# A change to a kernel

A Trainium2 kernel in raw Bass. Each change is traced through the code before it is run; then its result is given, and at the end why.

## The inputs

From the reference program:

~~~python
kernel_name = 'mk_flamingo_gated_d1_seqx_r8_226d17'
~~~

The reference program's inputs, by name, type and shape:

~~~text
x: float32 [32, 128, 128]
ctx_1024: float32 [32, 77, 128]
g_xattn: float32 [1]
g_ffn: float32 [1]
L0_xattn_W: float32 [128, 256]
L0_xattn_b: float32 [128]
L0_xattn_gamma: float32 [128]
L0_xattn_beta: float32 [128]
L0_ffn_gate_w: float32 [128, 8]
L0_ffn_w_gate: float32 [8, 128, 256]
L0_ffn_w_up: float32 [8, 128, 256]
L0_ffn_w_down: float32 [8, 256, 128]
L0_ffn_ws_gate: float32 [128, 256]
L0_ffn_ws_up: float32 [128, 256]
L0_ffn_ws_down: float32 [256, 128]
~~~

## The kernel

This version passes the check below.

~~~python
from contextlib import ExitStack
import concourse.bass as bass
from concourse import mybir
ALU = mybir.AluOpType
ACT = mybir.ActivationFunctionType
AX = mybir.AxisListType
F32 = mybir.dt.float32
F16 = mybir.dt.float16
P = 128
LN_EPS = 1e-5
TOPK_EPS = 1e-20
ACT_SCALE = 64.0
W_SCALE = 64.0
HID_SCALE = 4.0
def flamingo_gated_layer(nc, x, ctx_kv, g_xattn, g_ffn, W, b, gamma, beta,
                         gate_w, w_gate, w_up, w_down, ws_gate, ws_up, ws_down, out):
    B, S, H = x.shape
    V = ctx_kv.shape[1]
    E, _, D = w_gate.shape
    assert S == P and H == P and D == 2 * P
    T = 4
    G = B // T
    TH = T * H
    TV = T * V
    NE = E + 1
    C = D // P
    UNITS = C * NE
    NBUF = 3
    UBUF = 3
    HBUF = 6
    LAG = 2
    SQUARE_SCALE = (H * ACT_SCALE ** 2) ** -0.5
    assert NE % NBUF == 0 and UNITS % UBUF == 0 and UNITS % HBUF == 0
    with ExitStack() as stack:
        def sb(name, shape, dt=F32):
            return stack.enter_context(nc.sbuf_tensor(name, shape, dt))
        def ps(name, shape):
            return stack.enter_context(nc.psum_tensor(name, shape, F32))
        def sem(name):
            return stack.enter_context(nc.semaphore(name))
        ident = sb("ident", [P, P])
        w_rows = sb("w_rows", [P, 2 * H])
        w_ctx_T = sb("w_ctx_T", [P, H])
        w_qry_T = sb("w_qry_T", [P, H])
        gain = sb("gain", [P, TH])
        shift = sb("shift", [P, TH])
        g_raw = sb("g_raw", [P, 2])
        g_tanh = sb("g_tanh", [P, 2])
        ffn_gain = sb("ffn_gain", [P, 1])
        first_code = sb("first_code", [P, T, E])
        w_f32 = sb("w_f32", [P, NE, 3, D])
        w_hi = sb("w_hi", [P, NE, 3, D], F16)
        w_lo = sb("w_lo", [P, NE, 3, D], F16)
        gw_f32 = sb("gw_f32", [P, E])
        gw_hi = sb("gw_hi", [P, E], F16)
        gw_lo = sb("gw_lo", [P, E], F16)
        x_all = sb("x_all", [P, B * H])
        expd = sb("expd", [P, B * V])
        expd_sum = sb("expd_sum", [P, B])
        query_W = sb("query_W", [P, B * H])
        ctxW = sb("ctxW", [V + 1, B * H])
        hT_hi = sb("hT_hi", [P, B * S], F16)
        hT_lo = sb("hT_lo", [P, B * S], F16)
        stats = sb("stats", [P, 2 * T, 6])
        mean2 = sb("mean2", [P, 2 * T])
        mean = sb("mean", [P, T])
        sum_h = sb("sum_h", [P, T])
        neg_mean_h = sb("neg_mean_h", [P, T])
        neg_mean_sq = sb("neg_mean_sq", [P, T])
        mean_square_h = sb("mean_square_h", [P, T])
        scaled_eps = sb("scaled_eps", [P, T])
        mean_x = sb("mean_x", [P, B])
        half_diff = sb("half_diff", [P, 2 * T])
        sq_sum = sb("sq_sum", [P, 2 * T])
        var_x = sb("var_x", [P, B])
        rstd_x = sb("rstd_x", [P, B])
        var_eps = sb("var_eps", [P, T])
        var_eps_h = sb("var_eps_h", [P, T])
        rstd = sb("rstd", [P, T])
        rstd_h = sb("rstd_h", [P, T])
        bias_h = sb("bias_h", [P, T])
        minus_half = sb("minus_half", [P, 2 * T])
        ctx_in = sb("ctx_in", [V, 2, T, H])
        xn = sb("xn", [P, 2, TH])
        qT = sb("qT", [P, 2, TH])
        cT = sb("cT", [P, 2, TV])
        neg_max = sb("neg_max", [P, T])
        attn = sb("attn", [P, T, V])
        attn_rec = sb("attn_rec", [P, B])
        attnT = sb("attnT", [V + 1, TH])
        proj = sb("proj", [P, TH])
        xs = sb("xs", [P, TH])
        x1 = sb("x1", [P, TH])
        hn = sb("hn", [P, TH])
        logit = sb("logit", [P, T, E])
        top = sb("top", [P, T])
        code = sb("code", [P, T, E])
        best = sb("best", [P, T])
        one1 = sb("one1", [P, T, E])
        logit2 = sb("logit2", [P, T, E])
        one2 = sb("one2", [P, T, E])
        picked = sb("picked", [P, T, E])
        below_top = sb("below_top", [P, T, E])
        euler = sb("euler", [P, E])
        expo = sb("expo", [P, T, E])
        chosen = sb("chosen", [P, T, E])
        sum_all = sb("sum_all", [P, T])
        sum_two = sb("sum_two", [P, T])
        weight = sb("weight", [P, T, E])
        silu = sb("silu", [P, UBUF, TH])
        hid = sb("hid", [P, HBUF, TH])
        hid_hi = sb("hid_hi", [P, NBUF, C, TH], F16)
        hid_lo = sb("hid_lo", [P, NBUF, C, TH], F16)
        gate_ps = [ps(f"gate_ps{c}", [P, TH]) for c in range(C)]
        up_ps = [ps(f"up_ps{c}", [P, TH]) for c in range(C)]
        y_ps = [ps(f"y_ps{i}", [P, TH]) for i in range(2)]
        bank_a = ps("bank_a", [P, 512])
        bank_b = ps("bank_b", [P, 512])
        attn_bank = [gate_ps[1], bank_a]
        proj_bank = [up_ps[1], bank_b]
        score_ps, ctxW_ps, query_ps, w_T_ps = y_ps[0], y_ps[1], gate_ps[0], up_ps[0]
        x_starts = [0, T] + list(range(2 * T, B, 2 * T))
        x_parts = list(zip(x_starts, x_starts[1:] + [B]))
        x_in = [sem(f"x_in{i}") for i in range(len(x_parts))]
        ctx_landed = [sem(f"ctx_landed{i}") for i in range(2)]
        w_rows_in = sem("w_rows_in")
        small_in = sem("small_in")
        N_SMALL = 6
        w_chunks = [(0, 1), (1, 4), (4, 6), (6, NE)]
        DVE_LOW = 6
        w_in = [sem(f"w_in{i}") for i in range(len(w_chunks))]
        ident_ready = sem("ident_ready")
        consts_ready = sem("consts_ready")
        tanh_ready = sem("tanh_ready")
        gain_ready = sem("gain_ready")
        w_scaled = sem("w_scaled")
        w_hi_ready = sem("w_hi_ready")
        w_lo_dve = sem("w_lo_dve")
        w_lo_pool = sem("w_lo_pool")
        gw_hi_ready = sem("gw_hi_ready")
        gw_ready = sem("gw_ready")
        dve_step = sem("dve_step")
        pool_step = sem("pool_step")
        var_x_ready = sem("var_x_ready")
        rstd_x_ready = sem("rstd_x_ready")
        xn_ready = sem("xn_ready")
        xT_in_ps = sem("xT_in_ps")
        ctxT_in_ps = sem("ctxT_in_ps")
        qT_ready = sem("qT_ready")
        cT_ready = sem("cT_ready")
        score_in_ps = sem("score_in_ps")
        query_in_ps = sem("query_in_ps")
        ctxW_in_ps = sem("ctxW_in_ps")
        max_ready = sem("max_ready")
        exp_ready = sem("exp_ready")
        query_ready = sem("query_ready")
        ctxW_ready = sem("ctxW_ready")
        rec_ready = sem("rec_ready")
        attn_ready = sem("attn_ready")
        attnT_in_ps = sem("attnT_in_ps")
        attnT_ready = sem("attnT_ready")
        proj_in_ps = sem("proj_in_ps")
        var_ready = sem("var_ready")
        rstd_ready = sem("rstd_ready")
        xs_ready = sem("xs_ready")
        x1_ready = sem("x1_ready")
        neg_mean_h_ready = sem("neg_mean_h_ready")
        mean_square_h_ready = sem("mean_square_h_ready")
        var_h_ready = sem("var_h_ready")
        rstd_h_ready = sem("rstd_h_ready")
        bias_h_ready = sem("bias_h_ready")
        hn_ready = sem("hn_ready")
        hT_in_ps = sem("hT_in_ps")
        hT_hi_ready = sem("hT_hi_ready")
        hT_lo_ready = sem("hT_lo_ready")
        logit_in_ps = sem("logit_in_ps")
        logit_read = sem("logit_read")
        below_ready = sem("below_ready")
        expo_ready = sem("expo_ready")
        gate_in_ps = sem("gate_in_ps")
        up_in_ps = sem("up_in_ps")
        silu_ready = sem("silu_ready")
        hid_ready = sem("hid_ready")
        hid_hi_ready = sem("hid_hi_ready")
        hid_lo_ready = sem("hid_lo_ready")
        y_in_ps = sem("y_in_ps")
        y_added = sem("y_added")
        stored = sem("stored")
        x_d = x.rearrange("b p h -> p b h")
        out_d = out.rearrange("b p h -> p b h")
        ctx_d = ctx_kv.rearrange("b v h -> v b h")
        w_f32_flat = w_f32[:, :, :, :].rearrange("p e a d -> p (e a d)")
        w_lo_flat = w_lo[:, :, :, :].rearrange("p e a d -> p (e a d)")
        w_hi_flat = w_hi[:, :, :, :].rearrange("p e a d -> p (e a d)")
        PEELED = 4
        N_PAIRS = (G - PEELED) // 2
        assert G == PEELED + 2 * N_PAIRS
        x_v = x_all[:, :].rearrange("p (b h) -> p b h", h=H)
        block = stack.enter_context(nc.Block())
        def is_first(a):
            return isinstance(a, int) and a == 0
        def tile_cols(t, n=H):
            return slice(t * n, (t + 1) * n)
        def parts(t, e):
            return w_hi[:, e, t, :], w_lo[:, e, t, :]
        @block.sync
        def _(sp):
            def load_x(n):
                lo, hi = x_parts[n]
                sp.dma_start(x_v[:, lo:hi, :], x_d[:, lo:hi, :]).then_inc(x_in[n], 16)
            def load_weights(n):
                lo, hi = w_chunks[n]
                if lo == 0:
                    loads = ((0, ws_gate), (1, ws_up), (2, ws_down.rearrange("(p c) h -> p (c h)", c=C)))
                    for part, src in loads:
                        sp.dma_start(w_f32[:, 0, part, :], src).then_inc(w_in[n], 16)
                    return
                loads = ((0, w_gate, "e h d -> h e d"), (1, w_up, "e h d -> h e d"),
                         (2, w_down, "e (p c) h -> p e (c h)"))
                for part, src, order in loads:
                    sizes = {"c": C} if part == 2 else {}
                    sp.dma_start(w_f32[:, lo:hi, part, :],
                                 src[lo - 1:hi - 1].rearrange(order, **sizes)).then_inc(w_in[n], 16)
            def load_ctx(a, buf):
                sp.dma_start(ctx_in[:, buf, :, :], ctx_d[:, bass.ds(a * T, T), :]).then_inc(ctx_landed[buf], 16)
            load_x(0)
            load_ctx(0, 0)
            load_x(1)
            load_ctx(1, 1)
            for n in range(2, len(x_parts)):
                load_x(n)
            load_weights(0)
            load_weights(1)
            def load_ctx_pair(pair):
                for buf in range(2):
                    sp.wait_ge(ctxT_in_ps, 2 * pair + buf - 1)
                    load_ctx(2 * pair + buf, buf)
            load_ctx_pair(1)
            load_weights(2)
            with sp.Fori(2, G // 2) as pair:
                load_ctx_pair(pair)
            load_weights(3)
            def store(g):
                sp.wait_ge(y_added, 1 + NE * (g + 1))
                sp.dma_start(out_d[:, bass.ts(g, T), :], x_v[:, bass.ts(g, T), :]).then_inc(stored, 16)
            with sp.Fori(0, G) as g:
                store(g)
            sp.wait_ge(stored, 16 * G)
        @block.gpsimd
        def _(pool):
            pool.memset(ident[:, :], 0.0).then_inc(pool_step, 1)
            pool.memset(minus_half[:, :], -0.5).then_inc(consts_ready, 1)
            pool.wait_ge(pool_step, 1)
            pool.affine_select(out=ident[:, :], in_=ident[:, :], compare_op=ALU.not_equal, fill=1.0,
                               base=0, pattern=[[-1, P]], channel_multiplier=1).then_inc(ident_ready, 1)
            pool.wait_ge(consts_ready, 1)
            def rstd_x_pow(n):
                lo, hi = x_parts[n]
                pool.wait_ge(var_x_ready, n + 1)
                pool.tensor_tensor(rstd_x[:, lo:hi], var_x[:, lo:hi], minus_half[:, 0:hi - lo],
                                   ALU.pow).then_inc(rstd_x_ready, 1)
            def rstd_proj(a):
                pool.wait_ge(var_ready, a + 1)
                pool.tensor_tensor(rstd[:, :], var_eps[:, :], minus_half[:, 0:T], ALU.pow).then_inc(rstd_ready, 1)
            def rstd_x1(a):
                pool.wait_ge(mean_square_h_ready, a + 1)
                pool.tensor_tensor(var_eps_h[:, :], mean_square_h[:, :], scaled_eps[:, :],
                                   ALU.add).then_inc(var_h_ready, 1)
                pool.wait_ge(var_h_ready, a + 1)
                pool.tensor_tensor(rstd_h[:, :], var_eps_h[:, :], minus_half[:, 0:T], ALU.pow).then_inc(rstd_h_ready, 1)
                pool.wait_ge(rstd_h_ready, a + 1)
                pool.tensor_tensor(bias_h[:, :], neg_mean_h[:, :], rstd_h[:, :], ALU.mult).then_inc(bias_h_ready, 1)
            def shifted(a):
                if not is_first(a):
                    pool.wait_ge(x1_ready, a)
                pool.tensor_tensor(xs[:, :], x_all[:, bass.ts(a, TH)], shift[:, :], ALU.add).then_inc(xs_ready, 1)
            def route_exp(a, t):
                pool.wait_ge(below_ready, a + 1)
                pool.tensor_tensor(expo[:, t, :], euler[:, :], below_top[:, t, :], ALU.pow).then_inc(expo_ready, 1)
            def hid_low(g, k, c):
                s = NE * g + k
                u = C * s + c
                pool.wait_ge(hid_hi_ready, u + 1)
                pool.tensor_tensor(hid_lo[:, k % NBUF, c, :], hid[:, (C * k + c) % HBUF, :],
                                   hid_hi[:, k % NBUF, c, :], ALU.subtract).then_inc(hid_lo_ready, 1)
            def weight_high(e):
                pool.tensor_scalar(w_hi[:, e, :, :].rearrange("p a d -> p (a d)"),
                                   w_f32[:, e, :, :].rearrange("p a d -> p (a d)"),
                                   W_SCALE, 1.0, ALU.mult, ALU.mult).then_inc(w_hi_ready, 1)
            def weight_low(e):
                flat = w_f32[:, e, :, :].rearrange("p a d -> p (a d)")
                pool.tensor_scalar(flat, flat, W_SCALE, 1.0, ALU.mult, ALU.mult).then_inc(w_scaled, 1)
                pool.wait_ge(w_scaled, e - DVE_LOW + 1)
                pool.tensor_tensor(w_lo[:, e, :, :].rearrange("p a d -> p (a d)"), flat,
                                   w_hi[:, e, :, :].rearrange("p a d -> p (a d)"),
                                   ALU.subtract).then_inc(w_lo_pool, 1)
            rstd_x_pow(0)
            rstd_x_pow(1)
            pool.memset(attnT[:, :], 1.0).then_inc(consts_ready, 1)
            pool.memset(scaled_eps[:, :], LN_EPS / ACT_SCALE ** 2).then_inc(consts_ready, 1)
            for e in range(E):
                last = pool.memset(first_code[:, :, e:e + 1], float(E - e))
            last.then_inc(consts_ready, 1)
            pool.memset(euler[:, :], 2.718281828459045).then_inc(consts_ready, 1)
            rstd_x_pow(2)
            pool.wait_ge(tanh_ready, 1)
            for v in (gain, shift):
                pool.tensor_scalar(v[:, :], v[:, :], g_tanh[:, 0:1], 1.0, ALU.mult, ALU.mult).then_inc(gain_ready, 1)
            pool.tensor_scalar(ffn_gain[:, :], g_tanh[:, 1:2], 1.0 / (HID_SCALE * W_SCALE), 1.0,
                               ALU.mult, ALU.mult).then_inc(gain_ready, 1)
            for n in range(len(w_chunks)):
                pool.wait_ge(w_in[n], 48)
                for e in range(*w_chunks[n]):
                    weight_high(e)
                    if e == 0:
                        rstd_x_pow(3)
                    if e == 1:
                        rstd_x_pow(4)
                    if e == 2:
                        rstd_proj(0)
                        pool.wait_ge(consts_ready, 5)
                        pool.wait_ge(gain_ready, 3)
                        shifted(0)
                    if e == 5:
                        rstd_x1(0)
                    if e >= DVE_LOW:
                        pool.wait_ge(w_hi_ready, e + 1)
                        weight_low(e)
            hid_low(0, 0, 0)
            route_exp(0, 0)
            hid_low(0, 0, 1)
            route_exp(0, 1)
            hid_low(0, 1, 0)
            route_exp(0, 2)
            def body(g, last=False):
                for k in range(LAG, NE if last else NE + LAG):
                    if not last and k == 6:
                        rstd_x1(g + 1)
                    hid_low(g, k - 1, 1)
                    if k == 2:
                        route_exp(g, 3)
                    if not last:
                        if k == 10:
                            route_exp(g + 1, 1)
                    hid_low(g, k, 0)
                    if not last:
                        if k == 3:
                            shifted(g + 1)
                        if k == 4:
                            rstd_proj(g + 1)
                        if k == 9:
                            route_exp(g + 1, 0)
                        if k == 10:
                            route_exp(g + 1, 2)
                if last:
                    hid_low(g, NE - 1, 1)
            with pool.Fori(0, G - 1) as g:
                body(g)
            body(G - 1, last=True)
        @block.scalar
        def _(act):
            act.dma_start(w_rows[:, :], W).then_inc(w_rows_in, 16)
            act.dma_start(g_raw[:, 0:1], g_xattn.partition_broadcast(P)).then_inc(small_in, 16)
            act.dma_start(g_raw[:, 1:2], g_ffn.partition_broadcast(P)).then_inc(small_in, 16)
            act.dma_start(gw_f32[:, :], gate_w).then_inc(small_in, 16)
            for dst, src in ((gain, gamma), (shift, beta)):
                act.dma_start(dst[:, :].rearrange("p (t h) -> p t h", h=H),
                              src.unsqueeze(0).unsqueeze(0).to_broadcast([P, T, H])).then_inc(small_in, 16)
            act.dma_start(ctxW[V:V + 1, :].rearrange("o (b h) -> o b h", h=H),
                          b.unsqueeze(0).unsqueeze(0).to_broadcast([1, B, H])).then_inc(small_in, 16)
            def evac_qT(a, buf):
                act.wait_ge(xT_in_ps, a + 1)
                if not (isinstance(a, int) and a < 2):
                    act.wait_ge(query_in_ps, a - 1)
                act.copy(qT[:, buf, :], bank_a[:, :]).then_inc(qT_ready, 1)
            def evac_cT(a, buf):
                act.wait_ge(ctxT_in_ps, a + 1)
                if not (isinstance(a, int) and a < 2):
                    act.wait_ge(ctxW_in_ps, a - 1)
                act.copy(cT[:, buf, :], bank_b[:, 0:TV]).then_inc(cT_ready, 1)
            def softmax_exp(a):
                act.wait_ge(max_ready, a + 1)
                for t in range(T):
                    ins = act.activation(expd[:, bass.ds(a * TV + t * V, V)], score_ps[:, tile_cols(t, V)],
                                         ACT.Exp, bias=neg_max[:, t:t + 1],
                                         accum_out=expd_sum[:, bass.ds(a * T + t, 1)])
                ins.then_inc(exp_ready, 1)
            def evac_query(a):
                act.wait_ge(query_in_ps, a + 1)
                act.copy(query_W[:, bass.ts(a, TH)], query_ps[:, :]).then_inc(query_ready, 1)
            def evac_ctxW(a):
                act.wait_ge(ctxW_in_ps, a + 1)
                act.copy(ctxW[0:V, bass.ts(a, TH)], ctxW_ps[0:V, :]).then_inc(ctxW_ready, 1)
            def attn_div(a):
                if is_first(a):
                    act.wait_ge(rec_ready, 1)
                else:
                    act.wait_ge(attnT_in_ps, a)
                for t in range(T):
                    ins = act.mul(attn[:, t, :], expd[:, bass.ds(a * TV + t * V, V)],
                                  attn_rec[:, bass.ds(a * T + t, 1)])
                ins.then_inc(attn_ready, 1)
            def evac_attnT(a):
                act.wait_ge(attnT_in_ps, a + 1)
                if is_first(a):
                    act.wait_ge(consts_ready, 5)
                else:
                    act.wait_ge(proj_in_ps, a)
                act.copy(attnT[0:V, :], attn_bank[not is_first(a)][0:V, :]).then_inc(attnT_ready, 1)
            def squares_x1(a):
                act.wait_ge(neg_mean_h_ready, a + 1)
                if not is_first(a):
                    act.wait_ge(hT_in_ps, a)
                for t in range(T):
                    ins = act.activation(hn[:, tile_cols(t)], x1[:, tile_cols(t)], ACT.Square,
                                         scale=SQUARE_SCALE, bias=neg_mean_sq[:, t:t + 1], accum_out=mean_square_h[:, t:t + 1])
                ins.then_inc(mean_square_h_ready, 1)
            def norm_x1(a, half):
                act.wait_ge(bias_h_ready, a + 1)
                for t in range(half * T // 2, (half + 1) * T // 2):
                    ins = act.activation(hn[:, tile_cols(t)], x1[:, tile_cols(t)], ACT.Identity,
                                         scale=rstd_h[:, t:t + 1], bias=bias_h[:, t:t + 1])
                ins.then_inc(hn_ready, 1)
            def hT_high(a):
                act.wait_ge(hT_in_ps, a + 1)
                act.copy(hT_hi[:, bass.ts(a, TH)], attn_bank[not is_first(a)][:, :]).then_inc(hT_hi_ready, 1)
            def silu_unit(g, k, c):
                u = C * (NE * g + k) + c
                b = (C * k + c) % UBUF
                act.wait_ge(gate_in_ps, u + 1)
                if not isinstance(u, int) or u >= UBUF:
                    act.wait_ge(hid_ready, u - UBUF + 1)
                act.activation(silu[:, b, :], gate_ps[c][:, :], ACT.Silu,
                               scale=1.0 / (ACT_SCALE * W_SCALE)).then_inc(silu_ready, 1)
            def hid_high(g, k, c):
                s = NE * g + k
                u = C * s + c
                act.wait_ge(hid_ready, u + 1)
                act.wait_ge(y_in_ps, 1 + NE * g + max(k - NBUF + 1, 0))
                act.copy(hid_hi[:, k % NBUF, c, :], hid[:, (C * k + c) % HBUF, :]).then_inc(hid_hi_ready, 1)
            evac_qT(0, 0)
            evac_cT(0, 0)
            evac_qT(1, 1)
            evac_cT(1, 1)
            act.wait_ge(small_in, 16 * N_SMALL)
            act.activation(g_tanh[:, :], g_raw[:, :], ACT.Tanh).then_inc(tanh_ready, 1)
            act.mul(gw_hi[:, :], gw_f32[:, :], W_SCALE).then_inc(gw_hi_ready, 1)
            softmax_exp(0)
            attn_div(0)
            evac_query(0)
            evac_ctxW(0)
            evac_qT(2, 0)
            evac_cT(2, 0)
            evac_attnT(0)
            softmax_exp(1)
            evac_query(1)
            evac_ctxW(1)
            evac_qT(3, 1)
            evac_cT(3, 1)
            softmax_exp(2)
            evac_query(2)
            evac_ctxW(2)
            evac_qT(4, 0)
            evac_cT(4, 0)
            softmax_exp(3)
            evac_query(3)
            evac_ctxW(3)
            evac_qT(5, 1)
            evac_cT(5, 1)
            softmax_exp(4)
            evac_query(4)
            evac_ctxW(4)
            evac_qT(6, 0)
            evac_cT(6, 0)
            softmax_exp(5)
            evac_query(5)
            squares_x1(0)
            evac_ctxW(5)
            evac_qT(7, 1)
            evac_cT(7, 1)
            softmax_exp(6)
            norm_x1(0, 0)
            norm_x1(0, 1)
            evac_query(6)
            evac_ctxW(6)
            softmax_exp(7)
            hT_high(0)
            evac_query(7)
            evac_ctxW(7)
            act.wait_ge(rec_ready, 2)
            silu_unit(0, 0, 0)
            silu_unit(0, 0, 1)
            hid_high(0, 0, 0)
            silu_unit(0, 1, 0)
            hid_high(0, 0, 1)
            silu_unit(0, 1, 1)
            hid_high(0, 1, 0)
            def body(g, last=False):
                for k in range(LAG, NE if last else NE + LAG):
                    if not last and k == 8:
                        hT_high(g + 1)
                    if not last and k == 2:
                        attn_div(g + 1)
                    silu_unit(g, k, 0)
                    hid_high(g, k - 1, 1)
                    if not last and k == 7:
                        norm_x1(g + 1, 1)
                    silu_unit(g, k, 1)
                    hid_high(g, k, 0)
                    if not last:
                        if k == 5:
                            squares_x1(g + 1)
                        if k == 6:
                            norm_x1(g + 1, 0)
                        if k == 2:
                            evac_attnT(g + 1)
                if last:
                    hid_high(g, NE - 1, 1)
            with act.Fori(0, G - 1) as g:
                body(g)
            body(G - 1, last=True)
        @block.vector
        def _(dve):
            chain = {"base": 0, "n": 0}
            def link(ins):
                chain["n"] += 1
                ins.then_inc(dve_step, 1)
                dve.wait_ge(dve_step, chain["base"] + chain["n"])
            def norm_stats(src, n, mean, var, var_sem):
                for t in range(n):
                    ins = dve.bn_stats(stats[:, t, :], src(t))
                link(ins)
                m_even, m_odd = stats[:, 0:n, 1], stats[:, 0:n, 4]
                m2, diff, sq = mean2[:, 0:n], half_diff[:, 0:n], sq_sum[:, 0:n]
                dve.tensor_tensor(m2, m_even, m_odd, ALU.add)
                dve.tensor_tensor(diff, m_even, m_odd, ALU.subtract)
                link(dve.tensor_tensor(sq, stats[:, 0:n, 2], stats[:, 0:n, 5], ALU.add))
                dve.tensor_scalar(mean, m2, 0.5, None, ALU.mult)
                link(dve.tensor_tensor(diff, diff, diff, ALU.mult))
                link(dve.scalar_tensor_tensor(out=sq, in0=diff, scalar=H / 4, in1=sq,
                                              op0=ALU.mult, op1=ALU.add))
                dve.tensor_scalar(var, sq, 1.0 / H, LN_EPS, ALU.mult, ALU.add).then_inc(var_sem, 1)
            def x_tile(a):
                return lambda t: x_all[:, bass.ds(a * TH + t * H, H)]
            def row_max(a):
                dve.wait_ge(score_in_ps, a + 1)
                if not is_first(a):
                    dve.wait_ge(exp_ready, a)
                dve.tensor_reduce(neg_max[:, :], score_ps[:, 0:TV].rearrange("p (t v) -> p t v", v=V),
                                  AX.X, ALU.max, negate=True).then_inc(max_ready, 1)
            def proj_tile(t):
                return proj[:, tile_cols(t)]
            def x1_tile(t):
                return x1[:, tile_cols(t)]
            def whole_proj(a):
                dve.wait_ge(proj_in_ps, a + 1)
                link(dve.tensor_tensor(proj[:, :], proj_bank[not is_first(a)][:, :], query_W[:, bass.ts(a, TH)], ALU.add))
            def stats_proj():
                norm_stats(proj_tile, T, mean[:, :], var_eps[:, :], var_ready)
            def gain_proj(a):
                for t in range(T):
                    ins = dve.scalar_tensor_tensor(out=proj_tile(t), in0=proj_tile(t), scalar=mean[:, t:t + 1],
                                                   in1=gain[:, tile_cols(t)], op0=ALU.subtract, op1=ALU.mult)
                link(ins)
            def residual(a):
                dve.wait_ge(rstd_ready, a + 1)
                dve.wait_ge(xs_ready, a + 1)
                if not is_first(a):
                    dve.wait_ge(hn_ready, 2 * a)
                for t in range(T):
                    ins = dve.scalar_tensor_tensor(out=x1_tile(t), in0=proj_tile(t), scalar=rstd[:, t:t + 1],
                                                   in1=xs[:, tile_cols(t)], op0=ALU.mult, op1=ALU.add,
                                                   accum_out=sum_h[:, t:t + 1])
                ins.then_inc(x1_ready, 1)
                dve.wait_ge(x1_ready, a + 1)
                dve.tensor_scalar(neg_mean_sq[:, :], sum_h[:, :], -SQUARE_SCALE / H, None, ALU.mult)
                dve.tensor_scalar(neg_mean_h[:, :], sum_h[:, :], -1.0 / H, None, ALU.mult).then_inc(neg_mean_h_ready, 1)
            def hT_low(a):
                dve.wait_ge(hT_hi_ready, a + 1)
                cols = bass.ts(a, TH)
                dve.tensor_tensor(hT_lo[:, cols], attn_bank[not is_first(a)][:, :], hT_hi[:, cols],
                                  ALU.subtract).then_inc(hT_lo_ready, 1)
            def over(v):
                return v[:, :].unsqueeze(2).to_broadcast([P, T, E])
            def route_pick_first(a):
                dve.wait_ge(logit_in_ps, a + 1)
                dve.tensor_scalar(logit[:, :, :],
                                  proj_bank[not is_first(a)][:, 0:T * E].rearrange("p (t e) -> p t e", e=E),
                                  1.0 / (ACT_SCALE * W_SCALE), None, ALU.mult).then_inc(logit_read, 1)
                dve.wait_ge(logit_read, a + 1)
                link(dve.tensor_reduce(top[:, :], logit[:, :, :], AX.X, ALU.max))
                dve.tensor_tensor(below_top[:, :, :], logit[:, :, :], over(top),
                                  ALU.subtract).then_inc(below_ready, 1)
                link(dve.tensor_tensor(code[:, :, :], logit[:, :, :], over(top), ALU.is_ge))
                link(dve.tensor_tensor(code[:, :, :], code[:, :, :], first_code[:, :, :], ALU.mult))
                link(dve.tensor_reduce(best[:, :], code[:, :, :], AX.X, ALU.max))
                link(dve.tensor_tensor(one1[:, :, :], first_code[:, :, :], over(best), ALU.is_equal))
            def route_pick_second():
                link(dve.scalar_tensor_tensor(out=logit2[:, :, :], in0=one1[:, :, :], scalar=-1e30,
                                              in1=logit[:, :, :], op0=ALU.mult, op1=ALU.add))
                link(dve.tensor_reduce(top[:, :], logit2[:, :, :], AX.X, ALU.max))
                link(dve.tensor_tensor(code[:, :, :], logit2[:, :, :], over(top), ALU.is_ge))
                link(dve.tensor_tensor(code[:, :, :], code[:, :, :], first_code[:, :, :], ALU.mult))
                link(dve.tensor_reduce(best[:, :], code[:, :, :], AX.X, ALU.max))
                link(dve.tensor_tensor(one2[:, :, :], first_code[:, :, :], over(best), ALU.is_equal))
                link(dve.tensor_tensor(picked[:, :, :], one1[:, :, :], one2[:, :, :], ALU.add))
            def route_weights(a):
                dve.wait_ge(expo_ready, T * (a + 1))
                dve.tensor_reduce(sum_all[:, :], expo[:, :, :], AX.X, ALU.add)
                link(dve.tensor_tensor(chosen[:, :, :], expo[:, :, :], picked[:, :, :], ALU.mult))
                link(dve.tensor_reduce(sum_two[:, :], chosen[:, :, :], AX.X, ALU.add))
                link(dve.scalar_tensor_tensor(out=sum_two[:, :], in0=sum_all[:, :], scalar=TOPK_EPS,
                                              in1=sum_two[:, :], op0=ALU.mult, op1=ALU.add))
                link(dve.reciprocal(sum_two[:, :], sum_two[:, :]))
                link(dve.tensor_scalar(sum_two[:, :], sum_two[:, :], ffn_gain[:, 0:1], None, ALU.mult))
                link(dve.tensor_tensor(weight[:, :, :], chosen[:, :, :], over(sum_two), ALU.mult))
            def hid_unit(g, k, c):
                u = C * (NE * g + k) + c
                b = (C * k + c) % UBUF
                dve.wait_ge(up_in_ps, u + 1)
                dve.wait_ge(silu_ready, u + 1)
                if not isinstance(u, int) or u >= HBUF:
                    dve.wait_ge(y_in_ps, 1 + NE * g + k - HBUF // C + 1)
                dve.scalar_tensor_tensor(out=hid[:, (C * k + c) % HBUF, :], in0=up_ps[c][:, :],
                                         scalar=HID_SCALE / (ACT_SCALE * W_SCALE), in1=silu[:, b, :],
                                         op0=ALU.mult, op1=ALU.mult).then_inc(hid_ready, 1)
            def add_y(g, k):
                s = NE * g + k
                dve.wait_ge(y_in_ps, 1 + s + 1)
                dve.wait_ge(y_added, 1 + s)
                if k == 0:
                    ins = dve.scalar_tensor_tensor(out=x_all[:, bass.ts(g, TH)], in0=y_ps[0][:, :],
                                                   scalar=ffn_gain[:, 0:1], in1=x1[:, :], op0=ALU.mult, op1=ALU.add)
                else:
                    for t in range(T):
                        xt = x_tile(g)(t)
                        ins = dve.scalar_tensor_tensor(out=xt, in0=y_ps[k % 2][:, tile_cols(t)],
                                                       scalar=weight[:, t, k - 1:k], in1=xt,
                                                       op0=ALU.mult, op1=ALU.add)
                ins.then_inc(y_added, 1)
            def column(v, a):
                return lambda t: v[:, bass.ds(a * T + t, 1)]
            def norm_x(a, buf):
                if not (isinstance(a, int) and a < 2):
                    dve.wait_ge(xT_in_ps, a - 1)
                for t in range(T):
                    ins = dve.tensor_scalar(xn[:, buf, tile_cols(t)], x_tile(a)(t), column(mean_x, a)(t),
                                            column(rstd_x, a)(t), ALU.subtract, ALU.mult)
                ins.then_inc(xn_ready, 1)
            def stats_x(n):
                lo, hi = x_parts[n]
                dve.wait_ge(x_in[n], 16)
                norm_stats(x_tile(lo // T), hi - lo, mean_x[:, lo:hi], var_x[:, lo:hi],
                           var_x_ready)
            def attn_reciprocals(lo, hi):
                dve.wait_ge(exp_ready, hi)
                cols = slice(lo * T, hi * T)
                dve.reciprocal(attn_rec[:, cols], expd_sum[:, cols]).then_inc(rec_ready, 1)
            def weight_low(e):
                dve.wait_ge(w_hi_ready, e + 1)
                cols = bass.ts(e, 3 * D)
                dve.scalar_tensor_tensor(out=w_lo_flat[:, cols], in0=w_f32_flat[:, cols], scalar=W_SCALE,
                                         in1=w_hi_flat[:, cols], op0=ALU.mult, op1=ALU.subtract).then_inc(w_lo_dve, 1)
            stats_x(0)
            stats_x(1)
            dve.wait_ge(rstd_x_ready, 1)
            norm_x(0, 0)
            dve.wait_ge(y_in_ps, 1)
            dve.tensor_copy(w_ctx_T[:, :], w_T_ps[:, 0:H])
            dve.tensor_copy(w_qry_T[:, :], w_T_ps[:, H:2 * H]).then_inc(y_added, 1)
            dve.wait_ge(rstd_x_ready, 2)
            norm_x(1, 1)
            stats_x(2)
            row_max(0)
            dve.wait_ge(rstd_x_ready, 3)
            norm_x(2, 0)
            attn_reciprocals(0, 1)
            stats_x(3)
            row_max(1)
            norm_x(3, 1)
            dve.wait_ge(rstd_x_ready, 4)
            norm_x(4, 0)
            whole_proj(0)
            row_max(2)
            stats_x(4)
            row_max(3)
            norm_x(5, 1)
            stats_proj()
            row_max(4)
            dve.wait_ge(rstd_x_ready, 5)
            norm_x(6, 0)
            dve.wait_ge(gain_ready, 3)
            gain_proj(0)
            row_max(5)
            residual(0)
            norm_x(7, 1)
            weight_low(0)
            row_max(6)
            weight_low(1)
            row_max(7)
            for e in range(2, 4):
                weight_low(e)
            hT_low(0)
            attn_reciprocals(1, G)
            dve.wait_ge(gw_hi_ready, 1)
            dve.scalar_tensor_tensor(out=gw_lo[:, :], in0=gw_f32[:, :], scalar=W_SCALE, in1=gw_hi[:, :],
                                     op0=ALU.mult, op1=ALU.subtract).then_inc(gw_ready, 1)
            route_pick_first(0)
            route_pick_second()
            for e in range(4, DVE_LOW):
                weight_low(e)
            for k in range(LAG):
                for c in range(C):
                    hid_unit(0, k, c)
            def body(g, last=False):
                for k in range(LAG, NE + LAG):
                    if k < NE or not last:
                        hid_unit(g, k, 0)
                    if k == 3:
                        route_weights(g)
                    if not last:
                        if k == 4:
                            stats_proj()
                        if k == 5:
                            residual(g + 1)
                        if k == 8:
                            hT_low(g + 1)
                        if k == 9:
                            route_pick_first(g + 1)
                        if k == 10:
                            route_pick_second()
                    if k < NE or not last:
                        hid_unit(g, k, 1)
                    if not last:
                        if k == 3:
                            whole_proj(g + 1)
                        if k == 4:
                            gain_proj(g + 1)
                    add_y(g, k - LAG)
            before = chain["n"]
            per_body = 24
            with dve.Fori(0, G - 1) as g:
                chain["base"], chain["n"] = before + g * per_body, 0
                body(g)
                assert chain["n"] == per_body, chain["n"]
            chain["base"], chain["n"] = before + (G - 1) * per_body, 0
            body(G - 1, last=True)
        @block.tensor
        def _(pe):
            def transpose_in(a, buf, landed):
                pe.wait_ge(xn_ready, a + 1)
                if not is_first(a):
                    pe.wait_ge(qT_ready, a)
                for t in range(T):
                    ins = pe.transpose(bank_a[:, tile_cols(t)], xn[:, buf, tile_cols(t)], ident[:, :])
                ins.then_inc(xT_in_ps, 1)
                pe.wait_ge(ctx_landed[buf], 16 * landed)
                if not is_first(a):
                    pe.wait_ge(cT_ready, a)
                for t in range(T):
                    ins = pe.transpose(bank_b[:, tile_cols(t, V)], ctx_in[:, buf, t, :], ident[0:V, 0:V])
                ins.then_inc(ctxT_in_ps, 1)
            def scores(a, buf):
                pe.wait_ge(qT_ready, a + 1)
                pe.wait_ge(cT_ready, a + 1)
                if not is_first(a):
                    pe.wait_ge(exp_ready, a)
                for t in range(T):
                    ins = pe.matmul(score_ps[:, tile_cols(t, V)], qT[:, buf, tile_cols(t)],
                                    cT[:, buf, tile_cols(t, V)], start=True, stop=True)
                ins.then_inc(score_in_ps, 1)
                if not is_first(a):
                    pe.wait_ge(query_ready, a)
                for t in range(T):
                    ins = pe.matmul(query_ps[:, tile_cols(t)], qT[:, buf, tile_cols(t)], w_qry_T[:, :],
                                    start=True, stop=True)
                ins.then_inc(query_in_ps, 1)
                if not is_first(a):
                    pe.wait_ge(ctxW_ready, a)
                for t in range(T):
                    ins = pe.matmul(ctxW_ps[0:V, tile_cols(t)], cT[:, buf, tile_cols(t, V)], w_ctx_T[:, :],
                                    start=True, stop=True)
                ins.then_inc(ctxW_in_ps, 1)
            def transpose_attn(a):
                pe.wait_ge(attn_ready, a + 1)
                if not is_first(a):
                    pe.wait_ge(hT_lo_ready, a)
                for t in range(T):
                    ins = pe.transpose(attn_bank[not is_first(a)][0:V, tile_cols(t)], attn[:, t, :], ident[:, :])
                ins.then_inc(attnT_in_ps, 1)
            def project(a):
                pe.wait_ge(attnT_ready, a + 1)
                if is_first(a):
                    pe.wait_ge(small_in, 16 * N_SMALL)
                else:
                    pe.wait_ge(logit_read, a)
                for t in range(T):
                    ins = pe.matmul(proj_bank[not is_first(a)][:, tile_cols(t)], attnT[:, tile_cols(t)],
                                    ctxW[:, bass.ds(a * TH + t * H, H)], start=True, stop=True)
                ins.then_inc(proj_in_ps, 1)
            def transpose_h(a):
                pe.wait_ge(hn_ready, 2 * (a + 1))
                for t in range(T):
                    ins = pe.transpose(attn_bank[not is_first(a)][:, tile_cols(t)], hn[:, tile_cols(t)], ident[:, :])
                ins.then_inc(hT_in_ps, 1)
            def route_logits(a):
                pe.wait_ge(hT_lo_ready, a + 1)
                for t in range(T):
                    cols = bass.ds(a * TH + t * S, S)
                    o = proj_bank[not is_first(a)][:, tile_cols(t, E)]
                    pe.matmul(o, hT_hi[:, cols], gw_hi[:, :], start=True, stop=False)
                    pe.matmul(o, hT_hi[:, cols], gw_lo[:, :], start=False, stop=False)
                    ins = pe.matmul(o, hT_lo[:, cols], gw_hi[:, :], start=False, stop=True)
                ins.then_inc(logit_in_ps, 1)
            def gate_up(g, k, c):
                s = NE * g + k
                u = C * s + c
                cols = bass.ts(g + k // NE, TH)
                for part, bank, free, done in ((0, gate_ps[c], silu_ready, gate_in_ps),
                                               (1, up_ps[c], hid_ready, up_in_ps)):
                    wh, wl = parts(part, k % NE)
                    if not isinstance(u, int) or u >= C:
                        pe.wait_ge(free, u - 1)
                    pe.matmul(bank[:, :], wh[:, c:D:C], hT_hi[:, cols], start=True, stop=False)
                    pe.matmul(bank[:, :], wh[:, c:D:C], hT_lo[:, cols], start=False, stop=False)
                    pe.matmul(bank[:, :], wl[:, c:D:C], hT_hi[:, cols], start=False,
                              stop=True).then_inc(done, 1)
            def down(g, k):
                s = NE * g + k
                wh, wl = parts(2, k)
                o = y_ps[k % 2]
                pe.wait_ge(hid_lo_ready, C * (s + 1))
                pe.wait_ge(y_added, 1 + (s if k == 0 else s - 1))
                for t in range(T):
                    for c in range(C):
                        hh = hid_hi[:, k % NBUF, c, tile_cols(t)]
                        hl = hid_lo[:, k % NBUF, c, tile_cols(t)]
                        pe.matmul(o[:, tile_cols(t)], hh, wh[:, tile_cols(c, P)], start=(c == 0), stop=False)
                        pe.matmul(o[:, tile_cols(t)], hh, wl[:, tile_cols(c, P)], start=False, stop=False)
                        ins = pe.matmul(o[:, tile_cols(t)], hl, wh[:, tile_cols(c, P)], start=False,
                                        stop=(c == C - 1))
                ins.then_inc(y_in_ps, 1)
            pe.wait_ge(ident_ready, 1)
            pe.wait_ge(w_rows_in, 16)
            pe.transpose(w_T_ps[:, 0:H], w_rows[:, 0:H], ident[:, :])
            pe.transpose(w_T_ps[:, H:2 * H], w_rows[:, H:2 * H], ident[:, :]).then_inc(y_in_ps, 1)
            transpose_in(0, 0, 1)
            transpose_in(1, 1, 1)
            pe.wait_ge(y_added, 1)
            scores(0, 0)
            transpose_in(2, 0, 2)
            transpose_attn(0)
            scores(1, 1)
            project(0)
            transpose_in(3, 1, 2)
            scores(2, 0)
            with pe.Fori(0, N_PAIRS) as pair:
                for i in range(2):
                    a = 2 * pair + PEELED + i
                    transpose_in(a, i, pair + PEELED // 2 + 1)
                    scores(a - 1, (i + 1) % 2)
            scores(G - 1, 1)
            transpose_h(0)
            pe.wait_ge(exp_ready, G)
            pe.wait_ge(query_ready, G)
            pe.wait_ge(ctxW_ready, G)
            pe.wait_ge(gw_ready, 1)
            route_logits(0)
            pe.wait_ge(logit_read, 1)
            for k in range(LAG):
                pe.wait_ge(w_lo_dve, k + 1)
                for c in range(C):
                    gate_up(0, k, c)
            def body(g, last=False):
                for k in range(LAG, NE + LAG):
                    if k < DVE_LOW:
                        pe.wait_ge(w_lo_dve, k + 1)
                    elif k < NE:
                        pe.wait_ge(w_lo_pool, k - DVE_LOW + 1)
                    if not last and k == 9:
                        route_logits(g + 1)
                    if k < NE or not last:
                        gate_up(g, k, 0)
                    if not last and k == 3:
                        project(g + 1)
                    if k < NE or not last:
                        gate_up(g, k, 1)
                    if not last and k == 2:
                        transpose_attn(g + 1)
                    down(g, k - LAG)
                    if not last and k == 7:
                        transpose_h(g + 1)
            with pe.Fori(0, G - 1) as g:
                body(g)
            body(G - 1, last=True)
_INS = ["x", "ctx_1024", "g_xattn", "g_ffn", "L0_xattn_W", "L0_xattn_b", "L0_xattn_gamma", "L0_xattn_beta",
        "L0_ffn_gate_w", "L0_ffn_w_gate", "L0_ffn_w_up", "L0_ffn_w_down", "L0_ffn_ws_gate", "L0_ffn_ws_up",
        "L0_ffn_ws_down"]
def kernel(**inputs):
    import numpy as _np
    import concourse.bacc as _bacc
    from concourse import mybir as _mybir
    from concourse.bass_utils import run_bass_kernel_spmd as _run
    nc = _bacc.Bacc("TRN2", target_bir_lowering=False, num_devices=1)
    arrays, args = {}, []
    for name in _INS:
        a = _np.ascontiguousarray(inputs[name])
        arrays[f"in_{name}"] = a
        args.append(nc.dram_tensor(f"in_{name}", a.shape, _mybir.dt.from_np(a.dtype), kind="ExternalInput").ap())
    shape = inputs["x"].shape
    args.append(nc.dram_tensor("out_0", shape, _mybir.dt.float32, kind="ExternalOutput").ap())
    flamingo_gated_layer(nc, *args)
    r = _run(nc, [arrays], core_ids=[0])
    return r.results[0]["out_0"]
~~~

## The check

Each version is built for the chip and then run in the instruction-level simulator with its race detector on. The run must end, and the outputs must be finite and agree with the reference within bounds. A version can fail by a data race, a semaphore race, a deadlock, NaN or inf, wrong values, a read of memory that it has not written, or a refusal by the build. The simulator fills memory that was never written with NaN and refuses most reads of bytes that still belong to an earlier tile.

## Change 1, to the kernel above

~~~diff
--- before.py
+++ after.py
@@ -475,18 +475,13 @@
             softmax_exp(5)
             evac_query(5)
             squares_x1(0)
-            evac_ctxW(5)
             evac_qT(7, 1)
             evac_cT(7, 1)
             softmax_exp(6)
             norm_x1(0, 0)
             norm_x1(0, 1)
-            evac_query(6)
-            evac_ctxW(6)
             softmax_exp(7)
             hT_high(0)
-            evac_query(7)
-            evac_ctxW(7)
             act.wait_ge(rec_ready, 2)
             silu_unit(0, 0, 0)
             silu_unit(0, 0, 1)
@@ -652,6 +647,12 @@
                 dve.wait_ge(x_in[n], 16)
                 norm_stats(x_tile(lo // T), hi - lo, mean_x[:, lo:hi], var_x[:, lo:hi],
                            var_x_ready)
+            def evac_query(a):
+                dve.wait_ge(query_in_ps, a + 1)
+                dve.tensor_copy(query_W[:, bass.ts(a, TH)], query_ps[:, :]).then_inc(query_ready, 1)
+            def evac_ctxW(a):
+                dve.wait_ge(ctxW_in_ps, a + 1)
+                dve.tensor_copy(ctxW[0:V, bass.ts(a, TH)], ctxW_ps[0:V, :]).then_inc(ctxW_ready, 1)
             def attn_reciprocals(lo, hi):
                 dve.wait_ge(exp_ready, hi)
                 cols = slice(lo * T, hi * T)
@@ -691,27 +692,33 @@
             norm_x(6, 0)
             dve.wait_ge(gain_ready, 3)
             gain_proj(0)
+            norm_x(7, 1)
             row_max(5)
             residual(0)
-            norm_x(7, 1)
-            weight_low(0)
+            evac_ctxW(5)
             row_max(6)
-            weight_low(1)
-            row_max(7)
-            for e in range(2, 4):
-                weight_low(e)
-            hT_low(0)
-            attn_reciprocals(1, G)
+            evac_query(6)
+            evac_ctxW(6)
             dve.wait_ge(gw_hi_ready, 1)
             dve.scalar_tensor_tensor(out=gw_lo[:, :], in0=gw_f32[:, :], scalar=W_SCALE, in1=gw_hi[:, :],
                                      op0=ALU.mult, op1=ALU.subtract).then_inc(gw_ready, 1)
+            weight_low(0)
+            row_max(7)
+            weight_low(1)
+            weight_low(2)
+            evac_query(7)
+            evac_ctxW(7)
+            hT_low(0)
+            attn_reciprocals(1, G)
+            hid_unit(0, 0, 0)
             route_pick_first(0)
+            hid_unit(0, 0, 1)
             route_pick_second()
-            for e in range(4, DVE_LOW):
-                weight_low(e)
-            for k in range(LAG):
-                for c in range(C):
-                    hid_unit(0, k, c)
+            hid_unit(0, 1, 0)
+            weight_low(3)
+            hid_unit(0, 1, 1)
+            weight_low(4)
+            weight_low(5)
             def body(g, last=False):
                 for k in range(LAG, NE + LAG):
                     if k < NE or not last:
~~~

### Trace

1. The diff, hunk by hunk.
 - ScalarE prologue: drops `evac_ctxW(5)`, `evac_query(6)`, `evac_ctxW(6)`, `evac_query(7)`, `evac_ctxW(7)`. It touches `query_ps` (`gate_ps[0]`), `ctxW_ps` (`y_ps[1]`), `query_ready` and `ctxW_ready`.
 - VectorE definitions: adds `evac_query` and `evac_ctxW` built on `tensor_copy`, with the same banks, columns and semaphores.
 - VectorE prologue: `norm_x(7, 1)` moves ahead of `row_max(5)`. The five evacuations are inserted, and `gw_lo` moves up.
 - VectorE prologue, end: `weight_low(0..5)` is spread out. The four `hid_unit(0, k, c)` calls are interleaved with `route_pick_first(0)` and `route_pick_second()`, touching `up_ps`, `silu`, `hid`, `up_in_ps`, `silu_ready`, `hid_ready` and `logit_read`.
 - There is no hunk for TensorE, GpSimd or SP.

2. Legality of the new operands. `tensor_copy` reads fp32 PSUM and writes fp32 SBUF. The Trainium skill's PSUM page lets VectorE read PSUM and limits an instruction to one PSUM tensor input; each copy has one. The slice `ctxW[0:V, ...]` matches `ctxW_ps[0:V, :]`. This closes.

3. Do two producers on `query_ready` make a semaphore race? ScalarE gives increments 1 to 6 (a = 0..5) and VectorE gives 7 and 8.
 - VectorE's `evac_query(6)` waits `query_in_ps >= 7`. TensorE posts that only after `pe.wait_ge(query_ready, a)` with a = 6, so all six ScalarE increments have landed.
 - For `ctxW_ready`, ScalarE gives 1 to 5. VectorE's first is behind `ctxW_in_ps >= 6`, which follows TensorE's wait for 5.
 - No wait can be met by a mixed set; ordered by the `_in_ps` waits.

4. Do the moved evacuations order the banks and later readers?
 - `query_ps` is rewritten by `scores(7, 1)` behind `query_ready >= 7`, given by VectorE's copy of 6. `ctxW_ps` has the same pattern.
 - Before the gate matmuls reuse `gate_ps[0]`, TensorE waits `query_ready`, `ctxW_ready` and `exp_ready` at G = 8.
 - `ctxW` is read by `project`, after that wait. `query_W` is read in `whole_proj(a)`, behind `proj_in_ps >= a + 1`, which for a >= 1 TensorE posts after the same wait.

5. `norm_x(7, 1)` earlier. Its wait is `xT_in_ps >= 6`, so `transpose_in(5, 1, ...)` has finished with `xn` buffer 1. `rstd_x_ready >= 5` was waited for before `norm_x(6, 0)`. TensorE reaches `transpose_in(5)` before `scores(4)`, which `row_max(4)` has already waited for. No cycle.

6. Middle of the prologue, run by hand.
 - `row_max(5)` needs `score_in_ps >= 6`: `scores(5)` needs `exp_ready >= 5` and `qT_ready >= 6`, both available.
 - `residual(0)` needs `rstd_ready` and `xs_ready` from GpSimd at e = 2, which rest on `stats_proj()`, already issued.
 - `evac_ctxW(5)` needs `ctxW_in_ps >= 6`: TensorE needs `query_ready >= 5` and `ctxW_ready >= 5`, both from ScalarE's a = 4 copies.
 - `row_max(6)` needs `scores(6)`, which needs `exp_ready >= 6` from `softmax_exp(5)`. The query and ctxW parts need 6 and 6: ScalarE's `evac_query(5)` and VectorE's `evac_ctxW(5)`, both earlier.
 - `row_max(7)` needs `qT_ready >= 8`. ScalarE's `evac_qT(7, 1)` follows `squares_x1(0)`, whose `neg_mean_h_ready` came from `residual(0)`. It also needs `exp_ready >= 7`, after `row_max(6)`. Available.
 - `evac_query(7)` needs `query_in_ps >= 8`, behind `query_ready >= 7`, already given. `evac_ctxW(7)` is alike.
 - `hT_low(0)` needs `hT_hi_ready >= 1`: `norm_x1(0)` needs `bias_h_ready` from GpSimd's e = 5 step, which waits on nothing later on VectorE. `transpose_h(0)` then follows `scores(G - 1, 1)`.
 - The prologue reaches `attn_reciprocals(1, G)` without a stall.

7. Can the first interleaved `hid_unit(0, 0, 0)` start before `route_pick_first(0)`? Here u = 0 and its waits are `dve.wait_ge(up_in_ps, u + 1)`, i.e. 1, then `silu_ready >= 1`.
 - The only increment of `up_in_ps` is the last up matmul in `gate_up`. The first call is `gate_up(0, 0, 0)`, in TensorE's prologue.
 - The lines ahead of it are `route_logits(0)`, `pe.wait_ge(logit_read, 1)`, then the loop with `pe.wait_ge(w_lo_dve, k + 1)`.
 - `w_lo_dve >= 1` is satisfied: `weight_low(0)` has been issued.
 - `logit_read` is incremented by one instruction in the whole kernel, the `dve.tensor_scalar(logit[:, :, :], ...).then_inc(logit_read, 1)` in `route_pick_first`. Its first execution is `route_pick_first(0)`.
 - The new VectorE order is `hid_unit(0, 0, 0)`, then `route_pick_first(0)`. VectorE's stream sits at `up_in_ps >= 1` with value 0, so the increment of `logit_read` is never issued.
 - TensorE sits at `logit_read >= 1` with value 0, so `gate_up(0, 0, 0)` is never issued.

8. Could another engine break this cycle? ScalarE's `silu_unit(0, 0, 0)` waits `gate_in_ps >= 1`, also from `gate_up(0, 0, 0)`. GpSimd's `hid_low(0, 0, 0)` waits `hid_hi_ready`, downstream of `hid_ready`. SP's `store` waits `y_added >= 1 + NE`. None increments `up_in_ps` or `logit_read`. In the old order `route_pick_first(0)` came before every `hid_unit`, so the TensorE wait was met. The cycle has two members, VectorE and TensorE, and depends on no timing.

9. Remaining places. `hid_unit` calls no `link`, so `before` is unchanged and `per_body` stays 24. `gw_lo` moves earlier behind the same `gw_hi_ready` wait. `weight_low(3)` to `weight_low(5)` keep their order, so the `w_lo_dve` counts keep their meaning. No fault here.

10. Weighing. The evacuation handover looks ordered on every semaphore and bank. The interleave puts a VectorE wait for the first up matmul ahead of an increment that TensorE needs before issuing it. That stall is certain on every schedule, and nothing before it appears to race. The forecast is that the run stops with VectorE at `up_in_ps >= 1` and TensorE at `logit_read >= 1`.

Verdict before the run: it deadlocks (chance of passing: 2 in 100).

### Result

The version deadlocked.

~~~text
DeadlockException: Deadlock detected!
simulate(): machine quiescent with 13 timeline(s) still parked — deadlock:
  Core 0: PE waits for DVE, DVE waits for PE.
  The program has branches, so an instruction said to be still to come may never run.
  Core 0: PE is stuck at I-1946 (EventSemaphore, just before kernel.py:831): logit_read (Sem158) is 0 and must be >= 1. DVE I-1175 (TensorScalarPtr, kernel.py:582) would add 1, but comes 2 instructions after I-1172, where DVE is stuck; 1 more instruction would add to it.
  Core 0: DVE is stuck at I-1172 (EventSemaphore, just before kernel.py:619): up_in_ps (Sem162) is 0 and must be >= 1. PE I-1952 (Matmult, kernel.py:833) would add 1, but comes 6 instructions afte
~~~

## Trying a fix

Step 7 found it: PE at `logit_read` 0 needs DVE I-1175 in `route_pick_first(0)`, behind I-1172 in `hid_unit(0, 0, 0)`, where `up_in_ps` is 0. Only that order needs undoing. The message is cut after naming PE I-1952.

~~~diff
--- before.py
+++ after.py
@@ -711,6 +711,6 @@
             hT_low(0)
             attn_reciprocals(1, G)
+            route_pick_first(0)
             hid_unit(0, 0, 0)
-            route_pick_first(0)
             hid_unit(0, 0, 1)
             route_pick_second()
~~~

`logit_read` now rises before VectorE waits for an up matmul. The four hidden units need `w_lo_dve` only up to 2, and three low weights are already issued; `attn_reciprocals(1, G)` also precedes ScalarE's first `silu_unit`. No `link` count changes. The remaining risk is a fault behind the deadlock, such as in the shared `query_ready` and `ctxW_ready` counts, but TensorE's waits order those producers. A pass is likely. Chance of passing: 93 in 100.

The patched version passed the check.

The run confirms that the prologue ends and the outputs agree (not run on a chip). The patch cures the fault and adds no wait. It gives up one part of the change: `hid_unit(0, 0, 0)` no longer stands ahead of `route_pick_first(0)`. TensorE's prologue is another place to mend: `gate_up(0, 0, 0)` writes `gate_ps[0]` and `up_ps[0]`, not `up_ps[1]`, which holds the logits of group 0, so it could stand before `pe.wait_ge(logit_read, 1)`.

## Why change 1 failed

By the code, where a partner waits for an engine's increment before it issues a result, the in-order engine must issue that increment before it waits for that result. Before the change, VectorE ran `route_pick_first(0)` ahead of every `hid_unit`, and that order met TensorE's wait.

A chip would be expected to hang too (not run): the Trainium skill's page on debugging hangs lists an unsatisfiable set of semaphore waits as a cause.

The trace in hindsight. The forecast was right, and by the true cause. Step 7 decided it, and step 8 ruled out help from another engine. Step 4 is false for one call: "`ctxW` is read by `project`, after that wait". `project(0)` runs in the prologue, well before the waits for G = 8; it follows `scores(1, 1)`, whose `pe.wait_ge(ctxW_ready, 1)` orders ScalarE's first copy. The order holds, for another reason. The failing run showed that VectorE got past the handed-over evacuations of steps 3 to 6. The patched version keeps all of them on VectorE and passed with the race detector on, which agrees with the order that those steps found.

To carry over. When a consumer's wait is moved ahead of another block on an in-order engine, list the increments in that block and check whether the producer waits for one of them before it issues what the moved wait needs.
